# A change to a kernel

A Trainium2 kernel in raw Bass for eight cores. Each change is traced through the code before it is run; then its result is given, and at the end why.

## The inputs

The reference program's inputs, by name, type and shape, before any split over the cores:

~~~text
x: float32 [8, 112, 512]
ctx_2048: float32 [8, 375, 512]
mask_Bx1xSxS2_ff0: float32 [8, 1, 112, 375]
L0_xattn_ln1_scale: float32 [512]
L0_xattn_ln1_offset: float32 [512]
L0_xattn_wq1: float32 [512, 2048]
L0_xattn_bq1: float32 [2048]
L0_xattn_wk1: float32 [512, 2048]
L0_xattn_bk1: float32 [2048]
L0_xattn_wv1: float32 [512, 2048]
L0_xattn_bv1: float32 [2048]
L0_xattn_wo1: float32 [2048, 512]
L0_xattn_bo1: float32 [512]
L0_xattn_bias_k1: float32 [1, 1, 16, 128]
L0_xattn_bias_v1: float32 [1, 1, 16, 128]
L0_xattn_ln2_scale: float32 [512]
L0_xattn_ln2_offset: float32 [512]
L0_xattn_wq2: float32 [512, 2048]
L0_xattn_bq2: float32 [2048]
L0_xattn_wk2: float32 [512, 2048]
L0_xattn_bk2: float32 [2048]
L0_xattn_wv2: float32 [512, 2048]
L0_xattn_bv2: float32 [2048]
L0_xattn_wo2: float32 [2048, 512]
L0_xattn_bo2: float32 [512]
L0_xattn_bias_k2: float32 [1, 1, 16, 128]
L0_xattn_bias_v2: float32 [1, 1, 16, 128]
L0_xattn_ln_mlp_scale: float32 [512]
L0_xattn_ln_mlp_offset: float32 [512]
L0_xattn_w_fc1: float32 [512, 2048]
L0_xattn_b_fc1: float32 [2048]
L0_xattn_w_fc2: float32 [2048, 512]
L0_xattn_b_fc2: float32 [512]
L1_xattn_Wq: float32 [512, 512]
L1_xattn_bq: float32 [512]
L1_xattn_Wk: float32 [512, 128]
L1_xattn_bk: float32 [128]
L1_xattn_Wv: float32 [512, 128]
L1_xattn_bv: float32 [128]
L1_xattn_Wo: float32 [512, 512]
L1_xattn_bo: float32 [512]
L1_xattn_gamma: float32 [512]
L1_xattn_beta: float32 [512]
~~~

## The kernel

This version passes the check below. Parts that the changes do not touch are left out, as marked.

~~~python
from contextlib import ExitStack
import numpy as np
import concourse.bass as bass
from concourse import mybir
from concourse.alu_op_type import AluOpType as ALU
F32 = mybir.dt.float32
F32R = mybir.dt.float32r
ACT = mybir.ActivationFunctionType
AX = mybir.AxisListType
CORES = 8
P = 128
S, D = 112, 512
T = 375
T1 = T + 1
C = D // P
LAYERS = 2
H, HD = 16, 128
HG = 4
G = H // HG
GROUPS = LAYERS * G
TILES = [(0, 128), (128, 128), (256, T1 - 256)]
NT = len(TILES)
F = 2048
MG = F // D
KV, HS = 8, 16
J = 4
PAIRS = KV // 2
ORDER = [2 * p + a for a in range(2) for p in range(PAIRS)]
PICK = HS + PAIRS * P
PW = NT * P
# ... lines 31 to 33 left out
LN_STEPS = 6
PASSES = ((0, 0), (0, 1), (1, 0))
RAW = 3
KT = 6
PR = 4
PS = 3
TB = 4
P_BK, P_BV, P_BIASK = (i * LAYERS * H for i in range(3))
P_NORM = 3 * LAYERS * H
# ... lines 43 to 45 left out
P_ALL = P_BV1 + 1
BODY_BLOCKS = [
# ... lines 48 to 56 left out
FIRST_BLOCKS = [("K", 0), ("Q", 0), ("V", 0), ("K", 1)]
LAST_BLOCKS = [("A", 2), ("A", 3), ("B", 0), ("B", 1), ("B", 2), ("B", 3), ("LQ", 0), ("LO", 0)]
BLOCKS = FIRST_BLOCKS + sum(BODY_BLOCKS, []) + LAST_BLOCKS
BLOCK = {name: b for b, name in enumerate(BLOCKS)}
SLOT = {"K": 0, "Q": 1, "O": 2, "V": 3}
LAST_SLOT = {("K1", 0): 0, ("A", 0): 1, ("A", 1): 3, ("A", 2): 2, ("A", 3): 0, ("B", 0): 1, ("B", 1): 3, ("B", 2): 2, ("B", 3): 0,
             ("LQ", 0): 1, ("LO", 0): 3}
POOL_BLOCKS = [name for name in BLOCKS if name in (("V", 0), ("A", 2), ("B", 1), ("LQ", 0), ("LO", 0)) or name[0] == "O"
               or name[0] == "Q" and name[1] % G]
DVE_BLOCKS = [name for name in BLOCKS if name not in POOL_BLOCKS]
PT_TILES = 16
PT_ACT = [(k, t) for k in range(KV) for t in range(NT) if t == 0 or t == 2 and k % 4 == 3]
PT_DVE = [(k, t) for k in range(KV) for t in range(NT) if (k, t) not in PT_ACT]
def pt_tile(k, t):
    n = NT * k + t
    return n if n < PT_TILES else (n - PT_TILES) % J * NT + (n - PT_TILES) // J
def pt_free(k, t):
    return max(0, (NT * k + t - PT_TILES) // J + 1)
def low_count(name, chunk):
    if name in POOL_BLOCKS:
        return "w_lo_pool", 4 * POOL_BLOCKS.index(name) + chunk + 1
    return "w_lo", 4 * DVE_BLOCKS.index(name) + chunk + 1
def slot_of(name):
    return LAST_SLOT.get(name, SLOT.get(name[0]))
# ... lines 81 to 96 left out
NUMBER = {name: n for n, name in enumerate(projections())}
# ... lines 98 to 112 left out
def loads(b):
    return 16 * (b // RAW + (1 if b % RAW else 0))
def build(nc, x_d, ctx_d, mask_d, w_d, wv_d, par_d, pick_d, rows_d, qrow_d, vrow_d, gb_d, out_d):
    st = ExitStack()
    with st:
        def sb(name, shape, dt=F32):
            return st.enter_context(nc.sbuf_tensor(name, shape, dt))
        def sem(name):
            return st.enter_context(nc.semaphore(name))
        def f32(ap):
            return ap.bitcast(F32)
        def after(eng, s, count):
            if count > 0:
                eng.wait_ge(s, count)
        bank = [st.enter_context(nc.psum_tensor(f"bank{i}", [P, 512], F32)) for i in range(8)]
# ... lines 128 to 164 left out
        rz = sb("rz", [S, PR])
        zsum1 = sb("zsum1", [S, J, KV])
        p_sb = p_all[0:S, :].rearrange("p (s t) -> p s t", s=PS * J)
# ... lines 168 to 211 left out
        def wait_low(eng, name, chunk=3):
            s, count = low_count(name, chunk)
            eng.wait_ge(by_name[s], count)
        def weight_parts(name, chunk):
            b, cols = BLOCK[name], slice(chunk * D, (chunk + 1) * D)
            return w_split[:, slot_of(name), 0, cols], w_split[:, slot_of(name), 1, cols], w_raw[:, b % RAW, cols]
        def weights(name, lo):
            return w_split[:, slot_of(name), lo, :].rearrange("p (c n) -> p c n", c=4)
# ... lines 220 to 231 left out
            def load_query_row(w):
                if w:
                    sp.wait_ge(proj_out, NUMBER["Q", w - 1, 0] + 1)
                sp.dma_start(q_row[:, :], qrow_d[w:w + 1, :].partition_broadcast(S)).then_inc(q_row_loaded, 16)
            def load(b):
                for w in range(GROUPS):
                    if b == BLOCK[BODY_BLOCKS[w][0]] + RAW:
                        load_query_row(w + 1)
                wait_low(sp, BLOCKS[b - RAW])
                sp.dma_start(w_raw[:, b % RAW, :], w_d[b]).then_inc(w_loaded[b % RAW], 16)
# ... lines 242 to 260 left out
        def _(pool):
# ... lines 262 to 273 left out
            def key_columns(w):
                for h in range(HG):
                    n = HG * w + h
                    after(pool, s_mm, n - KT + 1)
                    pool.tensor_copy(kT_s[:, n % KT, :, 0:1], f32(kbias_s[:, :, n:n + 1])).then_inc(k_col, 1)
            def inverse_root(times):
                pool.wait_ge(ln_step, LN_STEPS * times + 3)
                pool.tensor_tensor(rstd[:, 1:2], rstd[:, 0:1], rstd[:, 3:4], ALU.pow).then_inc(root, 1)
            def add_bias_row(i):
                if i == 0:
                    pool.wait_ge(rows_loaded, 16)
                if i < 3:
                    pool.wait_ge(hn_out, i + 1)
                else:
                    pool.wait_ge(ht_mm, 5)
                pool.tensor_tensor(x_sb[:, :], x_sb[:, :], bo[:, i, :], ALU.add).then_inc(bo_add, 1)
            def value_row(w):
                pool.wait_ge(proj_out, NUMBER["V", w, 0] + 1)
                pool.dma_start(f32(v_s[0:1, :, 0, :]), f32(vbias_s[w:w + 1, :, :])).then_inc(v_row, 16)
            def split(name):
                for c in range(4):
                    hi, lo, full = weight_parts(name, c)
                    pool.wait_ge(w_hi, 4 * BLOCK[name] + c + 1)
                    pool.tensor_tensor(lo, full, f32(hi), ALU.subtract).then_inc(w_lo_pool, 1)
# ... lines 298 to 306 left out
            pool.wait_ge(pool_step, 4)
            pool.memset(p_sb[:, 0:PR, T1:PW], 0.0).then_inc(pads, 1)
            add_bias_row(0)
            for w in range(GROUPS):
# ... lines 311 to 314 left out
                if w == 0:
                    pool.wait_ge(wv_hi, 1)
                    pool.wait_ge(wv_lo, 1)
                    pool.wait_ge(pick_out, 1)
                    pool.memset(p_sb[:, PR:PS * J, T:PW], 0.0).then_inc(pads, 1)
                    pool.memset(v_wide[:, :, :, :], 0.0).then_inc(pads, 1)
                if w < GROUPS - 1:
# ... lines 322 to 326 left out
            pool.wait_ge(t_mm, HG * GROUPS)
            pool.memset(p_sb[:, 0:PR, T:T1], 0.0).then_inc(pads, 1)
            pool.memset(f32(kh_all[:, :, 0:1]), 0.0).then_inc(pads, 1)
            for name in (("B", 1), ("LQ", 0), ("LO", 0)):
# ... lines 331 to 334 left out
        def _(act):
            def split(b, c):
                name = BLOCKS[b]
                if b == 0:
                    act.wait_ge(first_loaded[c], 16)
                elif c == 0:
                    act.wait_ge(w_loaded[b % RAW], loads(b))
                    if release(name):
                        s, count = release(name)
                        act.wait_ge(by_name[s], count)
                hi, _, full = weight_parts(name, c)
                act.activation(hi, full, ACT.Copy).then_inc(w_hi, 1)
            def key_hi(w, h):
                n = HG * w + h
                act.wait_ge(proj_mm, NUMBER["K", w, h] + 1)
                after(act, s_mm, n - KT + 1)
                act.activation(kT_s[:, n % KT, 0, 1:T1], proj[NUMBER["K", w, h] % 3][:, 1:T1], ACT.Identity,
                               bias=par[:, P_BK + n:P_BK + n + 1]).then_inc(k_hi, 1)
            def value_hi(w, i):
                rows = TILES[i][1]
                act.wait_ge(proj_mm, NUMBER["V", w, i] + 1)
                after(act, pv_mm, HG * w)
                act.activation(v_s[0:rows, 0, i, :], proj[NUMBER["V", w, i] % 3][0:rows, :], ACT.Copy).then_inc(v_hi, 1)
            def exps(w, h):
                n = HG * w + h
                if n == 0:
                    act.wait_ge(pads, 1)
                act.wait_ge(max_done, n + 1)
                after(act, t_mm, n - PR + 1)
                act.activation(p_sb[:, n % PR, 0:T1], s_ps[n % 2][0:S, 0:T1], ACT.Exp, bias=nmax[:, n % PR:n % PR + 1],
                               accum_out=zsum[:, n % PR:n % PR + 1]).then_inc(exp_done, 1)
            def probs_hi(w, h):
                n = HG * w + h
                act.wait_ge(t_mm, n + 1)
                after(act, pv_mm, n - 1)
                act.activation(pT_s[:, n % 2, 0, :], t_ps[:, 0:NT * S], ACT.Copy).then_inc(pt_hi, 1)
            def heads_part(w, pair):
                act.wait_ge(pv_mm, HG * w + 2 * pair + 2)
                after(act, o_lo, 2 * w)
                act.activation(wide[:, 2 * pair:2 * pair + 2, :],
                               pv_ps[pair][:, 0:4 * S].rearrange("p (h l q) -> p h l q", h=2, l=2)[:, :, 1, :], ACT.Copy
                               ).then_inc(o_part, 1)
            def heads_hi(w, pair):
                hs = slice(2 * pair, 2 * pair + 2)
                act.wait_ge(o_add, 2 * w + pair + 1)
                after(act, y_mm, w)
                act.activation(oT_s[:, 0, hs], wide[:, hs, :], ACT.Copy).then_inc(o_hi, 1)
            def queries_hi(w):
                act.wait_ge(qt_mm, w + 1)
                act.activation(qT_s[:, 0], t_ps[:, 0:HG * S].rearrange("p (h q) -> p h q", h=HG), ACT.Copy, scale=SCALE0
                               ).then_inc(q_hi, 1)
            def input_hi(times):
                if times == 0:
                    act.wait_ge(par_loaded, 16)
                act.wait_ge(ht_mm, times + 1)
                at = P_NORM + times * 2 * C
                for c in range(2):
                    act.activation(hT[:, c, :], t_ps[:, c * S:(c + 1) * S], ACT.Identity, scale=par[:, at + c:at + c + 1],
                                   bias=par[:, at + C + c:at + C + c + 1]).then_inc(ht_act, 1)
                act.wait_ge(ht_act, 2 * (times + 1))
                act.activation(hb_s[:, 0, 0:2, :], hT[:, 0:2, :], ACT.Copy).then_inc(hb_hi, 1)
                act.wait_ge(ht_dve, 2 * (times + 1))
                act.activation(hb_s[:, 0, 2:4, :], hT[:, 2:4, :], ACT.Copy).then_inc(hb_hi, 1)
            def values1_weights(w):
                if w == 0:
                    act.wait_ge(wv_loaded, 16)
                    act.activation(wv_s[:, 0, :], wv_raw, ACT.Copy).then_inc(wv_hi, 1)
            def pick_matrix(w):
                if w == 0:
                    act.wait_ge(pick_loaded, 16)
                    act.activation(pick[:, :], pick_raw, ACT.Copy).then_inc(pick_out, 1)
            def load_table(i, function):
                act.activation(scratch[:, i:i + 1], par[0:S, 0:1], function, scale=0.0)
            def body_split(w):
                base = BLOCK[BODY_BLOCKS[w][0]]
                def some(first, end):
                    for k in range(first, end):
                        split(base + k // 4, k % 4)
                return some
            def body_first(w):
                some = body_split(w)
                some(0, 4)
                exps(w, 0)
                exps(w, 1)
                key_hi(w + 1, 0)
                key_hi(w + 1, 1)
                probs_hi(w, 0)
                probs_hi(w, 1)
                exps(w, 2)
                exps(w, 3)
                values1_weights(w)
                heads_part(w, 0)
                probs_hi(w, 2)
                some(4, 6)
                key_hi(w + 1, 2)
                probs_hi(w, 3)
                some(6, 8)
                heads_part(w, 1)
                heads_hi(w, 0)
                heads_hi(w, 1)
                queries_hi(w + 1)
                pick_matrix(w)
                some(8, 12)
                key_hi(w + 1, 3)
            def body(w):
                some = body_split(w)
                some(0, 3)
                exps(w, 0)
                value_hi(w, 0)
                exps(w, 1)
                some(3, 9)
                value_hi(w, 1)
                value_hi(w, 2)
                probs_hi(w, 0)
                probs_hi(w, 1)
                exps(w, 2)
                key_hi(w + 1, 0)
                key_hi(w + 1, 1)
                exps(w, 3)
                probs_hi(w, 2)
                heads_part(w, 0)
                some(9, 13)
                probs_hi(w, 3)
                some(13, 16)
                key_hi(w + 1, 2)
                heads_part(w, 1)
                heads_hi(w, 0)
                heads_hi(w, 1)
                queries_hi(w + 1)
                key_hi(w + 1, 3)
            def body_last(w):
                some = body_split(w)
                some(0, 6)
                exps(w, 0)
                exps(w, 1)
                probs_hi(w, 0)
                value_hi(w, 0)
                exps(w, 2)
                exps(w, 3)
                value_hi(w, 1)
                some(6, 7)
                value_hi(w, 2)
                probs_hi(w, 1)
                some(7, 10)
                probs_hi(w, 2)
                some(10, 12)
                probs_hi(w, 3)
                some(12, 13)
                heads_part(w, 0)
                key_hi(w + 1, 0)
                key_hi(w + 1, 1)
                heads_part(w, 1)
                heads_hi(w, 0)
                heads_hi(w, 1)
                key_hi(w + 1, 2)
                some(13, 16)
# ... lines 491 to 497 left out
            def keys1_hi(c):
                n = NUMBER["K1", 0, c]
                act.wait_ge(proj_mm, n + 1)
                if c == 0:
                    act.wait_ge(s_mm, HG * GROUPS)
                act.activation(kh_all[:, c, 1:T1], proj[n % 3][:, 1:T1], ACT.Identity,
                               bias=par[:, P_BK1 + c:P_BK1 + c + 1]).then_inc(k1_hi, 1)
            def split_all(name, part=range(4)):
                for c in part:
                    split(BLOCK[name], c)
            def gelus(m):
                act.wait_ge(gt_mm, m + 1)
                after(act, g_lo, m - 1)
                for f in range(HG):
                    act.activation(g32[m % 2][:, f, :], (t_ps, o_ps)[m % 2][:, f * S:(f + 1) * S], ACT.Gelu,
                                   bias=par[:, P_FC1 + HG * m + f:P_FC1 + HG * m + f + 1]).then_inc(gelu_done, 1)
            for c in range(C):
                act.wait_ge(ctx_loaded[c], 16)
                act.activation(ctx_s[:, 0, c, 1:T1], ctx_in[:, c, :], ACT.Copy).then_inc(ctx_hi, 1)
                split(0, c)
            split_all(("Q", 0))
# ... lines 519 to 525 left out
            split(BLOCK["K", 1], 0)
            split(BLOCK["K", 1], 1)
            queries_hi(0)
            split(BLOCK["K", 1], 2)
            split(BLOCK["K", 1], 3)
            value_hi(0, 0)
            value_hi(0, 1)
            value_hi(0, 2)
            for w in range(GROUPS - 1):
                (body_first if w % G == 0 else body_last if w % G == G - 1 else body)(w)
            w = GROUPS - 1
            some = body_split(w)
            some(0, 4)
            exps(w, 0)
            exps(w, 1)
            some(4, 6)
            value_hi(w, 0)
            probs_hi(w, 0)
            some(6, 9)
            exps(w, 2)
            value_hi(w, 1)
            probs_hi(w, 1)
            exps(w, 3)
            value_hi(w, 2)
            some(9, 12)
            probs_hi(w, 2)
            keys1_hi(0)
            probs_hi(w, 3)
            heads_part(w, 0)
            heads_part(w, 1)
            heads_hi(w, 0)
            heads_hi(w, 1)
            keys1_hi(1)
            some(12, 16)
            load_table(0, ACT.Gelu)
            keys1_hi(2)
            split_all(("A", 2))
            input_hi(LAYERS)
            keys1_hi(3)
            split_all(("A", 3))
# ... lines 566 to 576 left out
            for half in range(2):
                act.wait_ge(ht_mm, 4 + half)
                act.activation(hb_s[:, 0, 2 * half:2 * half + 2, :], q1_ps[half][:, 0:2 * S].rearrange("p (c q) -> p c q", c=2),
                               ACT.Copy).then_inc(hb_hi, 1)
            for half in range(2):
                act.wait_ge(qt_mm, GROUPS + half + 1)
                act.activation(qT_s[:, 0, 2 * half:2 * half + 2, :], q1_ps[half][:, 0:2 * S].rearrange("p (j q) -> p j q", j=2),
                               ACT.Copy, scale=SCALE1).then_inc(q_hi, 1)
            def picked_out(c):
                act.wait_ge(pick_mm, c + 1)
                act.activation(qh_all[:, c], t1_ps[c][:, 0:J * S].rearrange("p (j q) -> p j q", j=J), ACT.Copy
                               ).then_inc(qh_act, 1)
            def exps1(k, js):
                for j in js:
                    act.wait_ge(max1_done, J * k + j + 1)
                    i = k % PS * J + j
                    act.activation(p_sb[:, i, 0:T], p_sb[:, i, 0:T], ACT.Exp, bias=nmax1[:, i:i + 1], scale=-1.0,
                                   accum_out=zsum1[:, j, ORDER[k]:ORDER[k] + 1]).then_inc(exp1, 1)
            def probs1_out(k, t):
                if (k, t) in PT_ACT:
                    act.wait_ge(t1_mm, NT * k + t + 1)
                    after(act, pv1_mm, pt_free(k, t))
                    act.activation(pT1[pt_tile(k, t)], t1_ps[(NT * k + t) % TB][:, 0:J * S], ACT.Copy).then_inc(pt1_act, 1)
            picked_out(0)
            picked_out(2)
# ... lines 602 to 613 left out
            act.wait_ge(z_mm, 1)
            act.activation(z_sb[:, :, :], s_ps[0][:, 0:J * S].rearrange("p (j q) -> p j q", j=J), ACT.Copy).then_inc(z_out, 1)
            for half in range(2):
                js = slice(2 * half, 2 * half + 2)
# ... lines 618 to 620 left out
        def _(pe):
            done = [0]
            def product(out, pairs, part=None, weight=None):
                for i in part or range(len(pairs)):
                    l, r = pairs[i]
                    if weight:
                        wait_low(pe, weight, i)
                    for k, (a, b) in enumerate(PASSES):
                        mm = pe.matmul(out, l(a), r(b), start=(i == 0 and k == 0),
                                       stop=(i == len(pairs) - 1 and k == len(PASSES) - 1))
                return mm
            def projection(name, rows, cols, pairs, part=None, weight=None):
                n = NUMBER[name]
                if part is None or 0 in part:
                    assert n == done[0]
                    after(pe, proj_out, n - 2)
                mm = product(proj[n % 3][0:rows, 0:cols], pairs, part, weight)
                if part is None or len(pairs) - 1 in part:
                    mm.then_inc(proj_mm, 1)
                    done[0] += 1
            def keys(w, h, part=None):
                projection(("K", w, h), P, T1, [
                    (lambda l, c=c: weights(("K", w), l)[:, c, h * P:(h + 1) * P], lambda l, c=c: ctx_s[:, l, c, :])
                    for c in range(C)], part, ("K", w) if h == 0 else None)
            def values(w, i, part=None):
                first, rows = TILES[i]
                projection(("V", w, i), rows, D, [
                    (lambda l, c=c: ctx_s[:, l, c, first:first + rows], lambda l, c=c: weights(("V", w), l)[:, c, :])
                    for c in range(C)], part, ("V", w) if i == 0 else None)
            def from_input(name, block_name, times, part=range(C)):
                for c in part:
                    if c % 2 == 0:
                        pe.wait_ge(hb_lo, 2 * times - 1 + c // 2)
                    projection(name, S, D, [(lambda l, c=c: hb_s[:, l, c, :], lambda l, c=c: weights(block_name, l)[:, c, :])
                                            for c in range(C)], range(c, c + 1), block_name)
            def queries(w, part=range(C)):
                from_input(("Q", w, 0), ("Q", w), w // G + 1, part)
            def queries_turn(w, name):
                pe.wait_ge(proj_out, NUMBER[name] + 1)
                after(pe, pt_lo, HG * w)
                for h in range(HG):
                    mm = pe.transpose(t_ps[:, h * S:(h + 1) * S], q_sb[:, h * P:(h + 1) * P], ident[0:S, 0:S])
                mm.then_inc(qt_mm, 1)
            def scores(w, h):
                n = HG * w + h
                if h == 0:
                    pe.wait_ge(q_lo, w + 1)
                pe.wait_ge(proj_out, NUMBER["K", w, h] + 1)
                pe.wait_ge(k_col, n + 1)
                after(pe, exp_done, n - 1)
                product(s_ps[n % 2][0:S, 0:T1], [(lambda l: qT_s[:, l, h, :], lambda l: kT_s[:, n % KT, l, :])]).then_inc(s_mm, 1)
            def probs_turn(w, h):
                n = HG * w + h
                pe.wait_ge(p_norm, n + 1)
                after(pe, pt_lo, n)
                for t in range(NT):
                    mm = pe.transpose(t_ps[:, t * S:(t + 1) * S], p_sb[:, n % PR, t * P:(t + 1) * P], ident[0:S, 0:S])
                mm.then_inc(t_mm, 1)
# ... lines 679 to 695 left out
            def project(w, name, part=range(HG)):
                for h in part:
                    if h == 0:
                        pe.wait_ge(o_add, 2 * (w + 1))
                    if h % 2 == 0:
                        pe.wait_ge(o_lo, 2 * w + h // 2 + 1)
                    mm = product(y_ps[0:S, :], [(lambda l, h=h: oT_s[:, l, h, :], lambda l, h=h: weights(name, l)[:, h, :])
                                                for h in range(HG)], range(h, h + 1), name)
                if HG - 1 in part:
                    mm.then_inc(y_mm, 1)
            def turn_input(times, src):
                for c in range(C):
                    mm = pe.transpose((t_ps, y_ps)[c // 2][:, c % 2 * S:(c % 2 + 1) * S], src[:, c * P:(c + 1) * P],
                                      ident[0:S, 0:S])
                mm.then_inc(ht_mm, 1)
            def turn_normed(times):
                pe.wait_ge(hn_out, times + 1)
                after(pe, pt_lo, HG * G * times)
                turn_input(times, hn)
# ... lines 715 to 761 left out
            def body_last(w):
# ... lines 763 to 789 left out
                values(w + 1, 2, range(3, 4))
            def keys1(c, part=None):
                wk = lambda l, i: weights(("K1", 0), l)[:, i, c * P:(c + 1) * P]
                projection(("K1", 0, c), P, T1, [(lambda l, i=i: wk(l, i), lambda l, i=i: ctx_s[:, l, i, :]) for i in range(C)],
                           part, ("K1", 0) if c == 0 else None)
# ... lines 795 to 808 left out
            def fc1(m, part=range(C)):
                from_input(("F", m, 0), ("A", m), LAYERS + 1, part)
            def fc1_turn(m):
                pe.wait_ge(proj_out, NUMBER["F", m, 0] + 1)
                after(pe, gelu_done, HG * (m - 1))
                for f in range(HG):
                    mm = pe.transpose((t_ps, o_ps)[m % 2][:, f * S:(f + 1) * S], f_sb[:, m % 2, f * P:(f + 1) * P], ident[0:S, 0:S])
                mm.then_inc(gt_mm, 1)
            def fc2_part(m, f, half):
                cols = slice(half * D // 2, (half + 1) * D // 2)
                for k, (a, b) in enumerate(PASSES):
                    mm = pe.matmul(f2_ps[half][0:S, 0:D // 2], g_s[:, m % 2, a, f, :], weights(("B", m), b)[:, f, cols],
                                   start=(m == 0 and f == 0 and k == 0), stop=(m == MG - 1 and f == HG - 1 and k == 2))
                return mm
# ... lines 823 to 911 left out
            def pick_pair(c):
                pe.wait_ge(q_lo, GROUPS + 2)
                if c == 0:
                    pe.wait_ge(pick_out, 1)
                    pe.wait_ge(proj_out, NUMBER["V1", 0, 0] + 1)
                for l in range(2):
                    first = c * P + HS * (1 - l)
                    mm = pe.matmul(t1_ps[c][:, 0:J * S], pick[:, first:first + P],
                                   qT_s[:, l, :, :].rearrange("p j q -> p (j q)"), start=(l == 0), stop=(l == 1))
                mm.then_inc(pick_mm, 1)
            def picked(c):
                pe.wait_ge((qh_act, qh_dve)[c % 2], c // 2 + 1)
            def scores1(k, j):
                c, rows = ORDER[k] // 2, slice(ORDER[k] % 2 * 4 * HS, (ORDER[k] % 2 + 1) * 4 * HS)
                n = J * k + j
                if j == 0:
                    picked(c)
                if n == 0:
                    pe.wait_ge(proj_out, NUMBER["K1", 0, PAIRS - 1] + 1)
                    pe.wait_ge(pads, 5)
                after(pe, max1_done, n - 2)
                pe.matmul(s1_ps[n % 3][0:S, 0:T1], qh_all[rows, c, j, :], kh_all[rows, c, :],
                          start=True, stop=True).then_inc(s1_mm, 1)
            def turned_out(k, t):
                if (k, t) in PT_ACT:
                    pe.wait_ge(pt1_act, PT_ACT.index((k, t)) + 1)
                else:
                    pe.wait_ge(pt1_dve, PT_DVE.index((k, t)) + 1)
            def probs1_turn(k, t):
                n = NT * k + t
                if t == 0:
                    pe.wait_ge(exp1, J * (k + 1))
                if n >= TB:
                    turned_out((n - TB) // NT, (n - TB) % NT)
                else:
                    picked(n)
                for j in range(J):
                    mm = pe.transpose(t1_ps[n % TB][:, j * S:(j + 1) * S], p_sb[:, k % PS * J + j, t * P:(t + 1) * P],
                                      ident[0:S, 0:S])
                mm.then_inc(t1_mm, 1)
            def heads1_out(half, t):
                if half == 0 and t == 0:
                    pe.wait_ge(o_add, 2 * GROUPS)
                for k in range(PAIRS * half, PAIRS * (half + 1)):
                    turned_out(k, t)
                rows = P if t < NT - 1 else T - (NT - 1) * P
                for c in range(PAIRS):
                    k = PAIRS * half + c
                    mm = pe.matmul(o_ps[2 * HS * c:2 * HS * (c + 1), 0:J * S], v_wide[0:rows, t, ORDER[k], :],
                                   pT1[pt_tile(k, t)][0:rows, :], start=(half == 0 and t == 0), stop=(half == 1 and t == NT - 1))
                mm.then_inc(pv1_mm, 1)
# ... lines 963 to 1002 left out
        def _(dve):
            def low(out_hi, out_lo, full, s_hi, count, s_lo):
                dve.wait_ge(s_hi, count)
                dve.tensor_tensor(out_lo, full, f32(out_hi), ALU.subtract).then_inc(s_lo, 1)
            def split(b, c):
                if BLOCKS[b] in DVE_BLOCKS:
                    hi, lo, full = weight_parts(BLOCKS[b], c)
                    low(hi, lo, full, w_hi, 4 * b + c + 1, w_lo)
            def key_lo(w, h):
                n = HG * w + h
                dve.wait_ge(k_hi, n + 1)
                dve.scalar_tensor_tensor(kT_s[:, n % KT, 1, 1:T1], proj[NUMBER["K", w, h] % 3][:, 1:T1],
                                         par[:, P_BK + n:P_BK + n + 1], f32(kT_s[:, n % KT, 0, 1:T1]),
                                         ALU.add, ALU.subtract).then_inc(proj_out, 1)
            def value_lo(w, i):
                rows = TILES[i][1]
                low(v_s[0:rows, 0, i, :], v_s[0:rows, 1, i, :], proj[NUMBER["V", w, i] % 3][0:rows, :], v_hi, NT * w + i + 1, proj_out)
            def row_max(w, h):
                n = HG * w + h
                dve.wait_ge(s_mm, n + 1)
                dve.tensor_reduce(nmax[:, n % PR:n % PR + 1], s_ps[n % 2][0:S, 0:T1], AX.X, ALU.max, negate=True).then_inc(max_done, 1)
            def normalise(w, h):
                n = HG * w + h
                dve.wait_ge(exp_done, n + 1)
                dve.reciprocal(rz[:, n % PR:n % PR + 1], zsum[:, n % PR:n % PR + 1]).then_inc(z_inv, 1)
                dve.wait_ge(z_inv, n + 1)
                dve.tensor_scalar(p_sb[:, n % PR, 0:T1], p_sb[:, n % PR, 0:T1], rz[:, n % PR:n % PR + 1], None,
                                  ALU.mult).then_inc(p_norm, 1)
            def probs_lo(w, h):
                n = HG * w + h
                low(pT_s[:, n % 2, 0, :], pT_s[:, n % 2, 1, :], t_ps[:, 0:NT * S], pt_hi, n + 1, pt_lo)
            def heads_add(w, pair):
                dve.wait_ge(o_part, 2 * w + pair + 1)
                for h in range(2 * pair, 2 * pair + 2):
                    first, bias = h % 2 * 2 * S, P_BV + HG * w + h
                    ins = dve.scalar_tensor_tensor(wide[:, h, :], pv_ps[pair][:, first:first + S], par[:, bias:bias + 1],
                                                   wide[:, h, :], ALU.add, ALU.add)
                ins.then_inc(o_add, 1)
            def heads_lo(w, pair):
                hs = slice(2 * pair, 2 * pair + 2)
                low(oT_s[:, 0, hs], oT_s[:, 1, hs], wide[:, hs, :], o_hi, 2 * w + pair + 1, o_lo)
            def queries_out(name):
                dve.wait_ge(proj_mm, NUMBER[name] + 1)
                dve.wait_ge(q_row_loaded, 16 * (name[1] + 1))
                after(dve, qt_mm, name[1])
                dve.tensor_tensor(q_sb[:, :], proj[NUMBER[name] % 3][0:S, :], q_row[:, :], ALU.add).then_inc(proj_out, 1)
            def queries_lo(w):
                dve.wait_ge(q_hi, w + 1)
                dve.scalar_tensor_tensor(qT_s[:, 1], t_ps[:, 0:HG * S].rearrange("p (h q) -> p h q", h=HG), SCALE0,
                                         f32(qT_s[:, 0]), ALU.mult, ALU.subtract).then_inc(q_lo, 1)
            def add_out(n, s, count):
                dve.wait_ge(s, count)
                dve.wait_ge(bo_add, n // G + 1 if n < GROUPS else 4)
                after(dve, y_add, n)
                dve.tensor_tensor(x_sb[:, :], x_sb[:, :], y_ps[0:S, :], ALU.add).then_inc(y_add, 1)
            def values1_weights(w):
                if w == 0:
                    low(wv_s[:, 0, :], wv_s[:, 1, :], wv_raw, wv_hi, 1, wv_lo)
            def row_stats(times, eps):
                base = LN_STEPS * times
                if times == 0:
                    dve.wait_ge(x_loaded, 16)
                else:
                    dve.wait_ge(y_add, G * times)
                dve.bn_stats(stats[:, :], x_sb[:, :]).then_inc(ln_step, 1)
                dve.wait_ge(ln_step, base + 1)
                dve.bn_aggr(mv[:, :], stats[:, :]).then_inc(ln_step, 1)
                dve.wait_ge(ln_step, base + 2)
                dve.tensor_scalar(rstd[:, 0:1], mv[:, 1:2], eps, None, ALU.add).then_inc(ln_step, 1)
            def inverse_deviation(times):
                base = LN_STEPS * times + 3
                v, r, a = rstd[:, 0:1], rstd[:, 1:2], rstd[:, 2:3]
                dve.wait_ge(root, times + 1)
                dve.wait_ge(ln_step, base)
                dve.scalar_tensor_tensor(a, r, v, r, ALU.mult, ALU.mult).then_inc(ln_step, 1)
                dve.wait_ge(ln_step, base + 1)
                dve.tensor_scalar(a, a, -0.5, 1.5, ALU.mult, ALU.add).then_inc(ln_step, 1)
                dve.wait_ge(ln_step, base + 2)
                dve.tensor_tensor(r, r, a, ALU.mult).then_inc(ln_step, 1)
                dve.wait_ge(ln_step, base + 3)
            def normed(times):
                dve.tensor_scalar(hn[:, :], x_sb[:, :], mv[:, 0:1], rstd[:, 1:2], ALU.subtract, ALU.mult).then_inc(hn_out, 1)
            def input_lo(times):
                if times == 0:
                    dve.wait_ge(par_loaded, 16)
                dve.wait_ge(ht_mm, times + 1)
                at = P_NORM + times * 2 * C
                for c in range(2, 4):
                    dve.tensor_scalar(hT[:, c, :], y_ps[:, (c - 2) * S:(c - 1) * S], par[:, at + c:at + c + 1],
                                      par[:, at + C + c:at + C + c + 1], ALU.mult, ALU.add).then_inc(ht_dve, 1)
                for half in range(2):
                    cs = slice(2 * half, 2 * half + 2)
                    low(hb_s[:, 0, cs, :], hb_s[:, 1, cs, :], hT[:, cs, :], hb_hi, 2 * times + half + 1, hb_lo)
            def body_split(w):
                base = BLOCK[BODY_BLOCKS[w][0]]
                def some(first, end):
                    for k in range(first, end):
                        split(base + k // 4, k % 4)
                return some
            def split_all(name, part=range(4)):
                for c in part:
                    split(BLOCK[name], c)
            def body_first(w):
                some = body_split(w)
                row_max(w, 0)
                row_max(w, 1)
                normalise(w, 0)
                normalise(w, 1)
                row_max(w, 2)
                probs_lo(w, 0)
                key_lo(w + 1, 0)
                row_max(w, 3)
                probs_lo(w, 1)
                normalise(w, 2)
                normalise(w, 3)
                heads_add(w, 0)
                probs_lo(w, 2)
                key_lo(w + 1, 1)
                key_lo(w + 1, 2)
                probs_lo(w, 3)
                queries_out(("Q", w + 1, 0))
                values1_weights(w)
                heads_add(w, 1)
                heads_lo(w, 0)
                heads_lo(w, 1)
                queries_lo(w + 1)
                some(8, 12)
                add_out(w, y_mm, w + 1)
                key_lo(w + 1, 3)
            def body(w):
                some = body_split(w)
                row_max(w, 0)
                row_max(w, 1)
                normalise(w, 0)
                normalise(w, 1)
                some(0, 2)
                value_lo(w, 0)
                some(2, 4)
                value_lo(w, 1)
                value_lo(w, 2)
                probs_lo(w, 0)
                row_max(w, 2)
                row_max(w, 3)
                probs_lo(w, 1)
                normalise(w, 2)
                key_lo(w + 1, 0)
                probs_lo(w, 2)
                normalise(w, 3)
                key_lo(w + 1, 1)
                queries_out(("Q", w + 1, 0))
                probs_lo(w, 3)
                some(12, 15)
                heads_add(w, 0)
                heads_add(w, 1)
                heads_lo(w, 0)
                heads_lo(w, 1)
                key_lo(w + 1, 2)
                key_lo(w + 1, 3)
                queries_lo(w + 1)
                some(15, 16)
                add_out(w, y_mm, w + 1)
            def body_last(w):
                some = body_split(w)
                times = (w + 1) // G
                row_max(w, 0)
                row_max(w, 1)
                normalise(w, 0)
                some(0, 4)
                normalise(w, 1)
                row_max(w, 2)
                row_max(w, 3)
                probs_lo(w, 0)
                value_lo(w, 0)
                value_lo(w, 1)
                value_lo(w, 2)
                probs_lo(w, 1)
                normalise(w, 2)
                normalise(w, 3)
                some(8, 9)
                probs_lo(w, 2)
                some(9, 11)
                probs_lo(w, 3)
                heads_add(w, 0)
                heads_add(w, 1)
                heads_lo(w, 0)
                key_lo(w + 1, 0)
                heads_lo(w, 1)
                some(11, 13)
                key_lo(w + 1, 1)
                key_lo(w + 1, 2)
                add_out(w, y_mm, w + 1)
                row_stats(times, EPS0)
                some(13, 14)
# ... lines 1196 to 1208 left out
            def keys1_lo(c):
                n = NUMBER["K1", 0, c]
                dve.wait_ge(k1_hi, c + 1)
                for a in range(2):
                    rows = slice((4 * a + 2) * HS, 4 * (a + 1) * HS)
                    dve.scalar_tensor_tensor(kh_all[rows, c, 1:T1], proj[n % 3][rows, 1:T1], par[rows, P_BK1 + c:P_BK1 + c + 1],
                                             f32(kh_all[rows, c, 1:T1]), ALU.add, ALU.subtract
                                             ).then_inc((k1_lo, proj_out)[a], 1)
            def values1_out():
                dve.wait_ge(pads, 3)
                dve.wait_ge(proj_mm, NUMBER["V1", 0, 0] + 1)
                for t in range(NT):
                    rows = P if t < NT - 1 else T - (NT - 1) * P
                    for a in range(2):
                        src = proj[NUMBER["V1", 0, 0] % 3][0:rows, t * P:(t + 1) * P].rearrange("p (c n) -> p c n", c=PAIRS)
                        ins = dve.tensor_copy(v_wide[0:rows, t, a::2, a * HS:(a + 1) * HS], src[:, :, a * HS:(a + 1) * HS])
                ins.then_inc(proj_out, 1)
            def fc1_out(m):
                dve.wait_ge(proj_mm, NUMBER["F", m, 0] + 1)
                after(dve, gt_mm, m - 1)
                dve.tensor_copy(f_sb[:, m % 2, :], proj[NUMBER["F", m, 0] % 3][0:S, :]).then_inc(proj_out, 1)
            def gelu_parts(m):
                after(dve, fc2_mm, m - 1)
                dve.wait_ge(gelu_done, HG * (m + 1))
                dve.tensor_copy(g_s[:, m % 2, 0], g32[m % 2][:, :, :]).then_inc(g_hi, 1)
                low(g_s[:, m % 2, 0], g_s[:, m % 2, 1], g32[m % 2][:, :, :], g_hi, m + 1, g_lo)
            dve.wait_ge(consts, 2)
            for c in range(C):
                low(ctx_s[:, 0, c, 1:T1], ctx_s[:, 1, c, 1:T1], ctx_in[:, c, :], ctx_hi, c + 1, ctx_lo)
                split(0, c)
                if c == 1:
# ... lines 1240 to 1251 left out
            queries_out(("Q", 0, 0))
            split(BLOCK["K", 1], 0)
            queries_lo(0)
            split(BLOCK["K", 1], 1)
            split(BLOCK["K", 1], 2)
            split(BLOCK["K", 1], 3)
            value_lo(0, 0)
            value_lo(0, 1)
            value_lo(0, 2)
            for w in range(GROUPS - 1):
                (body_first if w % G == 0 else body_last if w % G == G - 1 else body)(w)
            w = GROUPS - 1
            some = body_split(w)
            row_max(w, 0)
            row_max(w, 1)
            normalise(w, 0)
            some(0, 3)
            row_max(w, 2)
            some(3, 4)
            probs_lo(w, 0)
            normalise(w, 1)
            value_lo(w, 0)
            value_lo(w, 1)
            row_max(w, 3)
            probs_lo(w, 1)
            normalise(w, 2)
            normalise(w, 3)
            value_lo(w, 2)
            some(8, 10)
            probs_lo(w, 2)
            some(10, 11)
            probs_lo(w, 3)
            some(11, 12)
            heads_add(w, 0)
            heads_add(w, 1)
            heads_lo(w, 0)
            heads_lo(w, 1)
            keys1_lo(0)
            keys1_lo(1)
            add_out(w, y_mm, w + 1)
            row_stats(LAYERS, EPS0)
            some(12, 13)
# ... lines 1294 to 1329 left out
            for half in range(2):
                js = slice(2 * half, 2 * half + 2)
                dve.wait_ge(q_hi, GROUPS + half + 1)
                dve.scalar_tensor_tensor(qT_s[:, 1, js, :], q1_ps[half][:, 0:2 * S].rearrange("p (j q) -> p j q", j=2), SCALE1,
                                         f32(qT_s[:, 0, js, :]), ALU.mult, ALU.subtract).then_inc(q_lo, 1)
            def picked_out(c):
                dve.wait_ge(pick_mm, c + 1)
                dve.tensor_copy(qh_all[:, c], t1_ps[c][:, 0:J * S].rearrange("p (j q) -> p j q", j=J)).then_inc(qh_dve, 1)
            def masked(k, js):
                if k == 0:
                    dve.wait_ge(mask_loaded, 16)
                    dve.wait_ge(pads, 4)
                after(dve, t1_mm, NT * (k - PS + 1))
                for j in js:
                    i = k % PS * J + j
                    n = J * k + j
                    dve.wait_ge(s1_mm, n + 1)
                    dve.tensor_tensor_reduce(p_sb[:, i, 0:T], s1_ps[n % 3][0:S, 1:T1], mask_sb[:, :], -1.0, 3.4e38,
                                             ALU.add, ALU.min, nmax1[:, i:i + 1]).then_inc(max1_done, 1)
            def probs1_out(k, t):
                if (k, t) in PT_DVE:
                    dve.wait_ge(t1_mm, NT * k + t + 1)
                    after(dve, pv1_mm, pt_free(k, t))
                    dve.tensor_copy(pT1[pt_tile(k, t)], t1_ps[(NT * k + t) % TB][:, 0:J * S]).then_inc(pt1_dve, 1)
# ... lines 1354 to 1374 left out
            for half in range(2):
                js = slice(2 * half, 2 * half + 2)
                dve.tensor_tensor(wide[:, js, :], o_ps[:, 2 * half * S:2 * (half + 1) * S].rearrange("p (j q) -> p j q", j=2),
                                  z_sb[:, js, :], ALU.mult).then_inc(o_norm, 1)
            for half in range(2):
                js = slice(2 * half, 2 * half + 2)
# ... lines 1381 to 1395 left out
            dve.wait_ge(ln_step, base + 2)
            dve.tensor_scalar(rstd[:, 0:1], mv[:, 1:2], EPS1, None, ALU.add).then_inc(ln_step, 1)
            dve.wait_ge(gb_loaded, 16)
            dve.scalar_tensor_tensor(x_sb[:, :], x_sb[:, :], mv[:, 0:1], gb[:, 0, :], ALU.subtract, ALU.mult).then_inc(fin, 1)
            inverse_deviation(3)
            dve.wait_ge(fin, 1)
            for half in range(2):
                cols = slice(half * D // 2, (half + 1) * D // 2)
                dve.scalar_tensor_tensor(x_sb[:, cols], x_sb[:, cols], rstd[:, 1:2], gb[:, 1, cols], ALU.mult, ALU.add).then_inc(fin, 1)
def lay_out(a):
    f = {k: np.asarray(v) for k, v in a.items()}
    def w_in(w):
        return w.reshape(C, P, -1).transpose(1, 0, 2).reshape(P, -1)
    L = lambda name, i: f[f"L0_xattn_{name}{i + 1}"]
    by_j = lambda v: v.reshape(v.shape[:-1] + (KV, J, HS)).swapaxes(-3, -2).reshape(v.shape)
    def four_times(v):
        v = v.reshape(v.shape[:-1] + (KV, 1, HS))
        return np.concatenate([v] * 4, axis=-2).reshape(v.shape[:-3] + (4 * KV * HS,))
# ... lines 1414 to 1451 left out
def kernel(**inputs):
    import concourse.bacc as bacc
    from concourse.bass_utils import run_bass_kernel_spmd
    nc = bacc.Bacc("TRN2", target_bir_lowering=False, num_devices=1)
    cores = [{k: np.ascontiguousarray(v) for k, v in core.items()} for core in lay_out(inputs)]
    args = [nc.dram_tensor(k, v.shape, mybir.dt.from_np(v.dtype), kind="ExternalInput").ap() for k, v in cores[0].items()]
    out = nc.dram_tensor("out", (S, D), F32, kind="ExternalOutput").ap()
    build(nc, *args, out)
    r = run_bass_kernel_spmd(nc, cores, core_ids=list(range(CORES)))
    return np.stack([r.results[b]["out"] for b in range(CORES)])
~~~

## The check

Each version is built for the chip and then run in the instruction-level simulator with its race detector on. The run must end, and the outputs must be finite and agree with the reference within bounds. A version can fail by a data race, a semaphore race, a deadlock, NaN or inf, wrong values, a read of memory that it has not written, or a refusal by the build. The simulator fills memory that was never written with NaN and refuses most reads of bytes that still belong to an earlier tile.

## Change 1, to the kernel above

~~~diff
--- before.py
+++ after.py
@@ -363,6 +363,11 @@
                 after(act, t_mm, n - PR + 1)
                 act.activation(p_sb[:, n % PR, 0:T1], s_ps[n % 2][0:S, 0:T1], ACT.Exp, bias=nmax[:, n % PR:n % PR + 1],
                                accum_out=zsum[:, n % PR:n % PR + 1]).then_inc(exp_done, 1)
+            def normalise(w, h):
+                n = HG * w + h
+                act.wait_ge(z_inv, n + 1)
+                act.activation(p_sb[:, n % PR, 0:T1], p_sb[:, n % PR, 0:T1], ACT.Copy, scale=rz[:, n % PR:n % PR + 1]
+                               ).then_inc(p_norm, 1)
             def probs_hi(w, h):
                 n = HG * w + h
                 act.wait_ge(t_mm, n + 1)
@@ -416,13 +421,17 @@
                 some(0, 4)
                 exps(w, 0)
                 exps(w, 1)
+                normalise(w, 0)
                 key_hi(w + 1, 0)
+                normalise(w, 1)
                 key_hi(w + 1, 1)
                 probs_hi(w, 0)
                 probs_hi(w, 1)
                 exps(w, 2)
                 exps(w, 3)
+                normalise(w, 2)
                 values1_weights(w)
+                normalise(w, 3)
                 heads_part(w, 0)
                 probs_hi(w, 2)
                 some(4, 6)
@@ -442,16 +451,21 @@
                 exps(w, 0)
                 value_hi(w, 0)
                 exps(w, 1)
-                some(3, 9)
+                normalise(w, 0)
+                some(3, 4)
+                normalise(w, 1)
+                some(4, 9)
                 value_hi(w, 1)
                 value_hi(w, 2)
                 probs_hi(w, 0)
                 probs_hi(w, 1)
                 exps(w, 2)
                 key_hi(w + 1, 0)
+                normalise(w, 2)
                 key_hi(w + 1, 1)
                 exps(w, 3)
                 probs_hi(w, 2)
+                normalise(w, 3)
                 heads_part(w, 0)
                 some(9, 13)
                 probs_hi(w, 3)
@@ -467,11 +481,15 @@
                 some(0, 6)
                 exps(w, 0)
                 exps(w, 1)
+                normalise(w, 0)
                 probs_hi(w, 0)
+                normalise(w, 1)
                 value_hi(w, 0)
                 exps(w, 2)
                 exps(w, 3)
+                normalise(w, 2)
                 value_hi(w, 1)
+                normalise(w, 3)
                 some(6, 7)
                 value_hi(w, 2)
                 probs_hi(w, 1)
@@ -538,15 +556,20 @@
             some(0, 4)
             exps(w, 0)
             exps(w, 1)
-            some(4, 6)
+            normalise(w, 0)
+            some(4, 5)
+            normalise(w, 1)
+            some(5, 6)
             value_hi(w, 0)
             probs_hi(w, 0)
             some(6, 9)
             exps(w, 2)
             value_hi(w, 1)
+            normalise(w, 2)
             probs_hi(w, 1)
             exps(w, 3)
             value_hi(w, 2)
+            normalise(w, 3)
             some(9, 12)
             probs_hi(w, 2)
             keys1_hi(0)
@@ -1021,13 +1044,10 @@
                 n = HG * w + h
                 dve.wait_ge(s_mm, n + 1)
                 dve.tensor_reduce(nmax[:, n % PR:n % PR + 1], s_ps[n % 2][0:S, 0:T1], AX.X, ALU.max, negate=True).then_inc(max_done, 1)
-            def normalise(w, h):
+            def inverse_sum(w, h):
                 n = HG * w + h
                 dve.wait_ge(exp_done, n + 1)
                 dve.reciprocal(rz[:, n % PR:n % PR + 1], zsum[:, n % PR:n % PR + 1]).then_inc(z_inv, 1)
-                dve.wait_ge(z_inv, n + 1)
-                dve.tensor_scalar(p_sb[:, n % PR, 0:T1], p_sb[:, n % PR, 0:T1], rz[:, n % PR:n % PR + 1], None,
-                                  ALU.mult).then_inc(p_norm, 1)
             def probs_lo(w, h):
                 n = HG * w + h
                 low(pT_s[:, n % 2, 0, :], pT_s[:, n % 2, 1, :], t_ps[:, 0:NT * S], pt_hi, n + 1, pt_lo)
@@ -1106,15 +1126,15 @@
                 some = body_split(w)
                 row_max(w, 0)
                 row_max(w, 1)
-                normalise(w, 0)
-                normalise(w, 1)
+                inverse_sum(w, 0)
+                inverse_sum(w, 1)
                 row_max(w, 2)
                 probs_lo(w, 0)
                 key_lo(w + 1, 0)
                 row_max(w, 3)
                 probs_lo(w, 1)
-                normalise(w, 2)
-                normalise(w, 3)
+                inverse_sum(w, 2)
+                inverse_sum(w, 3)
                 heads_add(w, 0)
                 probs_lo(w, 2)
                 key_lo(w + 1, 1)
@@ -1133,8 +1153,8 @@
                 some = body_split(w)
                 row_max(w, 0)
                 row_max(w, 1)
-                normalise(w, 0)
-                normalise(w, 1)
+                inverse_sum(w, 0)
+                inverse_sum(w, 1)
                 some(0, 2)
                 value_lo(w, 0)
                 some(2, 4)
@@ -1144,10 +1164,10 @@
                 row_max(w, 2)
                 row_max(w, 3)
                 probs_lo(w, 1)
-                normalise(w, 2)
+                inverse_sum(w, 2)
                 key_lo(w + 1, 0)
                 probs_lo(w, 2)
-                normalise(w, 3)
+                inverse_sum(w, 3)
                 key_lo(w + 1, 1)
                 queries_out(("Q", w + 1, 0))
                 probs_lo(w, 3)
@@ -1166,9 +1186,9 @@
                 times = (w + 1) // G
                 row_max(w, 0)
                 row_max(w, 1)
-                normalise(w, 0)
+                inverse_sum(w, 0)
                 some(0, 4)
-                normalise(w, 1)
+                inverse_sum(w, 1)
                 row_max(w, 2)
                 row_max(w, 3)
                 probs_lo(w, 0)
@@ -1176,8 +1196,8 @@
                 value_lo(w, 1)
                 value_lo(w, 2)
                 probs_lo(w, 1)
-                normalise(w, 2)
-                normalise(w, 3)
+                inverse_sum(w, 2)
+                inverse_sum(w, 3)
                 some(8, 9)
                 probs_lo(w, 2)
                 some(9, 11)
@@ -1264,18 +1284,18 @@
             some = body_split(w)
             row_max(w, 0)
             row_max(w, 1)
-            normalise(w, 0)
+            inverse_sum(w, 0)
             some(0, 3)
             row_max(w, 2)
             some(3, 4)
             probs_lo(w, 0)
-            normalise(w, 1)
+            inverse_sum(w, 1)
             value_lo(w, 0)
             value_lo(w, 1)
             row_max(w, 3)
             probs_lo(w, 1)
-            normalise(w, 2)
-            normalise(w, 3)
+            inverse_sum(w, 2)
+            inverse_sum(w, 3)
             value_lo(w, 2)
             some(8, 10)
             probs_lo(w, 2)
~~~

### Trace

**1. Diff, hunk by hunk.**
- ACT gains `normalise(w, h)`: it waits `z_inv >= n + 1`, scales `p_sb[:, n % PR, 0:T1]` in place by `rz[:, n % PR]`, and increments `p_norm`.
- ACT `body_first`: normalise 0 after `exps(w, 1)`, 1 after `key_hi(w + 1, 0)`, 2 after `exps(w, 3)`, 3 after `values1_weights`.
- ACT `body`: 0 after `exps(w, 1)`, 1 after `some(3, 4)`, 2 after `key_hi(w + 1, 0)`, 3 after `probs_hi(w, 2)`.
- ACT `body_last`: 0 after `exps(w, 1)`, 1 after `probs_hi(w, 0)`, 2 after `exps(w, 3)`, 3 after `value_hi(w, 1)`.
- ACT last group (w = 7): 0 after `exps(w, 1)`, 1 after `some(4, 5)`, 2 after `value_hi(w, 1)`, 3 after `value_hi(w, 2)`.
- DVE `normalise` becomes `inverse_sum`: it keeps the `exp_done` wait and the reciprocal with `z_inv`, and drops the self-wait and the multiply.
- Five DVE hunks rename the calls at unchanged places.

**2. Is the new operand legal on ACT?** `p_sb` and `rz` are both SBUF F32, on partitions 0 to S-1. The scale is an [S, 1] column. The Trainium skill's "ScalarE: Activation LUTs" says that scale and bias may be immediates or per-partition pointer operands. No PSUM is involved and the shapes match (112 x 376). No printed line gives a ground for refusal.

**3. Are `p_sb` bytes ordered?** `exps` for n writes slot n % 4 and increments `exp_done`. DVE waits `exp_done >= n + 1`, takes the reciprocal and increments `z_inv`. ACT then waits `z_inv >= n + 1`. So exp n has completed, its accumulator output included, before the scale reads it; this does not rely on ACT queue order. PE transposes after `p_norm >= n + 1`. The Pool pad memsets cover `T1:PW` at the start, which is disjoint from `0:T1`; the `T:T1` memset waits for `t_mm` at 32, after every normalise.

**4. Slot reuse of `rz` and `zsum`.** Take n = 4 over n = 0. The DVE reciprocal for 4 waits `exp_done >= 5`. `exps` for 4 waits `t_mm >= 1`. That transpose waited `p_norm >= 1`, meaning the ACT scale for 0 has read `rz` slot 0. `zsum` slot 0 was read by the reciprocal that the scale waited for. The middle case n = 14 over 10 has the same chain: `exp_done >= 15`, `t_mm >= 11`, `p_norm >= 11`. The ordering is closed by `after(act, t_mm, n - PR + 1)`.

**5. Semaphores.** Among printed lines, `z_inv` is incremented only by DVE, in order, and `p_norm` only by ACT, in order. Each wait value is met by one particular increment.

**6. Can the queues cycle in `body_first`, w = 0?** ACT issues exps 0, exps 1, normalise 0. DVE issues row_max 0, row_max 1, inverse_sum 0, inverse_sum 1, so `z_inv` reaches 1 and 2 without later ACT work. Normalise 1 now sits behind `key_hi(1, 0)`, which needs a K product on PE. Could PE put the turn for head 1 ahead of that product? `probs_turn(0, 1)` waits `pt_lo >= 1`, so it needs `probs_hi(0, 0)`, which already followed both `key_hi` calls in the old ACT order; the passing kernel therefore already needs these products first. Normalise 2 needs inverse_sum 2, behind `probs_lo(0, 1)` and `row_max(0, 3)`. On ACT, `probs_hi(0, 1)` and exps 2 are ahead of normalise 2, so nothing turns back. Normalise 3 follows the wv load, which already preceded `probs_hi(0, 2)`, itself required by turn 3. No cycle appears here.

**7. `body`, w = 1 (n = 4 to 7).** DVE reaches inverse_sum 0 and 1 after the two row maxima, ahead of its value parts. Normalise 0 on ACT now lies behind `value_hi(1, 0)`; whether PE issues `values(1, 0)` before `probs_turn(1, 0)` is in left-out lines, so this stays undecided. Normalise 2 waits `z_inv >= 7`: DVE gets there after value_lo 0 to 2, probs_lo 0, row_max 2 and 3, and probs_lo 1. ACT has value_hi 0 to 2 and probs_hi 0 and 1 ahead of normalise 2, so those waits can be met. Normalise 3 waits 8: DVE needs `probs_lo(1, 2)`, fed by `probs_hi(1, 2)` just ahead of it on ACT. Those two places hold.

**8. `body_last`, w = 3 (n = 12 to 15).** ACT order is exps 0, exps 1, normalise 0, probs_hi 0, normalise 1, value_hi 0, exps 2, exps 3, normalise 2, value_hi 1, normalise 3, some(6, 7), value_hi 2, probs_hi 1. DVE order is row_max 0, row_max 1, inverse_sum 0, some(0, 4), inverse_sum 1, row_max 2, row_max 3, probs_lo 0, value_lo 0, value_lo 1, value_lo 2, probs_lo 1, inverse_sum 2.
- Normalise 0 waits `z_inv >= 13` and normalise 1 waits 14. DVE reaches both, because chunks 0 to 5 are already split on ACT.
- Normalise 2 has n = 14 and waits `z_inv >= 15`. That increment comes from inverse_sum 2.

Does DVE get there? `value_lo(3, 1)` waits `v_hi >= NT * w + i + 1` = 3 * 3 + 1 + 1 = 11. Earlier groups gave 9 and `value_hi(3, 0)` gives 10. The eleventh is `value_hi(3, 1)`, which stands behind normalise 2 in ACT's own queue.

**9. Is there another way out of that wait?** `v_hi` is incremented only in ACT's `value_hi`, and `z_inv` printed only in `inverse_sum`. ACT issues its stream in order, so it holds at `z_inv >= 15` with the value at 14, and DVE holds at `v_hi >= 11` with the value at 10. PE order does not enter. In the old code the multiply sat on DVE, so ACT went on to value_hi 1, value_hi 2 and probs_hi 1 without `z_inv`. The cycle holds on every schedule.

**10. Remaining place, w = 7 (n = 28 to 31).** ACT places normalise 2, waiting `z_inv >= 31`, before `probs_hi(7, 1)`. DVE has `probs_lo(7, 1)`, waiting `pt_hi >= 30`, before inverse_sum 2. This is a second cycle of the same kind, met only later.

**11. Weighing.** Memory ordering for the moved scale closes through `z_inv`, `p_norm` and `t_mm`, and the operands show no violation. The certain fault is at w = 3: ACT's normalise 2 and DVE's `value_lo(3, 1)` wait on each other. The left-out PE order for w = 1 could only make a stall come sooner, of the same class. The forecast is a deadlock.

Verdict before the run: it deadlocks (chance of passing: 2 in 100).

### Result

The version deadlocked.

~~~text
DeadlockException: Deadlock detected!
simulate(): machine quiescent with 26 timeline(s) still parked — deadlock:
  core 0 I-111: parked on SemWait { wait: SyncWait { sync_type: semaphore, id: 189, ant_name: Some("w_lo_pool"), wait_mode: sem_ge_imm, wait_value: Some(32), wait_reg: None }, receive_overhead_ns: 0 }
  core 0 I-2247: parked on SemWait { wait: SyncWait { sync_type: semaphore, id: 157, ant_name: Some("proj_out"), wait_mode: sem_ge_imm, wait_value: Some(32), wait_reg: None }, receive_overhead_ns: 12 }
  core 0 I-300: parked on SemWait { wait: SyncWait { sync_type: semaphore, id: 136, ant_name: Some("w_hi"), wait_mode: sem_ge_imm, wait_value: Some(67), wait_reg: None }, receive_overhead_ns: 35 }
  core 0 I-4133: parked on SemWait { wait: SyncWait { sync_type: semaphore, id: 139, ant_name: Some("v_hi"), wait_mode: sem_ge_imm, wait_value: Some(11), wait_reg: None }, receive_overhead_ns: 7 }
[cut]
~~~

## Trying a fix

Steps 8 and 9 name it: I-4133, waiting for `v_hi` at 11, is DVE's `value_lo(3, 1)`. The cut message shows no `z_inv` line. Besides step 10's pair, w = 7 has another: `normalise(w, 1)` precedes `probs_hi(w, 0)`, while DVE puts `probs_lo(w, 0)` before `inverse_sum(w, 1)`.

~~~diff
--- before.py
+++ after.py
@@ -488,10 +488,10 @@
                 exps(w, 2)
                 exps(w, 3)
-                normalise(w, 2)
                 value_hi(w, 1)
-                normalise(w, 3)
                 some(6, 7)
                 value_hi(w, 2)
                 probs_hi(w, 1)
+                normalise(w, 2)
+                normalise(w, 3)
                 some(7, 10)
                 probs_hi(w, 2)
@@ -558,14 +558,13 @@
             exps(w, 1)
             normalise(w, 0)
-            some(4, 5)
-            normalise(w, 1)
-            some(5, 6)
+            some(4, 6)
             value_hi(w, 0)
             probs_hi(w, 0)
+            normalise(w, 1)
             some(6, 9)
             exps(w, 2)
             value_hi(w, 1)
+            probs_hi(w, 1)
             normalise(w, 2)
-            probs_hi(w, 1)
             exps(w, 3)
             value_hi(w, 2)
~~~

Each moved scale now follows the ACT results that DVE needs before its reciprocal, and still precedes the next head's `probs_hi`. Counts, operands and the `z_inv`, `p_norm` and `t_mm` chain stay the same. The stall at w = 3 suggests that `body_first` and `body` hold. The main risk is left-out PE or Pool order at w = 7, which the first run never reached; the printed waits make a cycle there unlikely. Chance of passing: 91 in 100.

The patched version passed the check.

The run bears out both placements together: every group ended and the outputs agreed with the reference; it was not run on a chip. The patch removes the pair of waits at w = 3 and both pairs at w = 7. No run tested the w = 7 hunk alone. Some early placement is given up: at w = 3 heads 2 and 3 are scaled only after `probs_hi(w, 1)`. The forecast on PE and Pool order rested partly on left-out lines.

## Why change 1 failed

Decided by the code. Each engine here issues in order and holds at an unmet wait, so a new wait on ACT is safe only if DVE can reach the producer without a count that ACT issues after that wait.

In the kernel before the change the multiply sat on DVE, so no printed ACT instruction waited on `z_inv`.

A chip would hang too, since each engine here holds at an unmet wait and no other printed line raises `z_inv` or `v_hi` (not run).

The trace in hindsight. The forecast was right, by the real cause. Steps 8 and 9 decided it.

Step 1 is false: "Five DVE hunks rename the calls". There are six after the definition hunk.

Step 10 names a real cycle but misses an earlier one at w = 7. ACT's `normalise(w, 1)` waits `z_inv` >= 30 ahead of `probs_hi(w, 0)`, while DVE's `probs_lo(w, 0)` waits `pt_hi` >= 29 ahead of `inverse_sum(w, 1)`. The patched version has neither.

Step 7 left the PE order at w = 1 open because of left-out lines. DVE's arrival at w = 3 in the first run shows that group ran through.

To carry over. When an operation moves from one in-order engine to another and leaves its producer behind, list both queues for every group variant. For each new wait, check that neither the producer nor anything ahead of it needs, directly or through another engine, a count issued after that wait. For each increment that moved, check in the same way that nothing ahead of it on its new queue needs it.
